# Retiming of the first attention pass (row maxima of the next head group) within the twelve score steps of the current group

A Trainium2 kernel in raw Bass, reviewed for correctness before it was run.

## The reference

~~~python
import numpy as np
import jax
import jax.numpy as jnp
def _softmax(x, axis=-1):
    return jax.nn.softmax(x, axis=axis)
def _gelu(x):
    return jax.nn.gelu(x, approximate=True)
def _silu(x):
    return jax.nn.silu(x)
def _sigmoid(x):
    return jax.nn.sigmoid(x)
def _layernorm(x, axis=-1, eps=1e-05):
    m = jnp.mean(x, axis=axis, keepdims=True)
    v = jnp.var(x, axis=axis, keepdims=True)
    return (x - m) / jnp.sqrt(v + eps)
def _scatter_add(tgt, idx, src, axis=0):
    return tgt.at[idx].add(src)
def _segment_sum(src, seg, n):
    return jax.ops.segment_sum(src, seg, n)
kernel_name = 'mk_adaln_d1_jaxref_r4_3edea1'
def setup_inputs(seed: int=0):
    np.random.seed(seed)
    _w = jnp.asarray
    def _L0_attn_setup():
        import jax, jax.numpy as jnp
        import numpy as np
        N_HEAD = 16
        W_SCALE = 0.02
        key = jax.random.key(seed)
        ks = jax.random.split(key, 9)
        B, T, C = (4, 512, 256)
        x = jax.random.normal(ks[0], (B, T, C), dtype=jnp.float32)
        def w(k):
            return jax.random.normal(k, (C, C), dtype=jnp.float32) * W_SCALE
        return {'x': x, 'Wq': w(ks[1]), 'bq': jnp.zeros((C,), jnp.float32), 'Wk': w(ks[2]), 'bk': jnp.zeros((C,), jnp.float32), 'Wv': w(ks[3]), 'bv': jnp.zeros((C,), jnp.float32), 'Wp': w(ks[4]), 'bp': jnp.zeros((C,), jnp.float32)}
    _L0_attn_in = _L0_attn_setup()
    def _L0_ffn_setup():
        import jax, jax.numpy as jnp
        import numpy as np
        DIM = 256
        DEPTH = 2
        HEADS = 8
        DIM_HEAD = 64
        WINDOW = 128
        INNER = HEADS * DIM_HEAD
        HID = int(DIM * 4 * 2 / 3)
        B, N = (2, 2048)
        QK_SCALE = 8.0
        def shift_token(t):
            t1, t2 = jnp.split(t, 2, axis=-1)
            t2 = jnp.pad(t2, ((0, 0), (1, 0), (0, 0)))[:, :-1]
            return jnp.concatenate([t1, t2], axis=-1)
        def l2norm(t):
            return t / jnp.clip(jnp.linalg.norm(t, axis=-1, keepdims=True), 1e-12)
        def rotate_half(x):
            x1, x2 = jnp.split(x, 2, axis=-1)
            return jnp.concatenate([-x2, x1], axis=-1)
        def rotary_xpos(q, k):
            n = q.shape[-2]
            half_idx = jnp.arange(0, DIM_HEAD, 2, dtype=jnp.float32)
            inv_freq = 1.0 / 10000.0 ** (half_idx / DIM_HEAD)
            t = jnp.arange(n, dtype=jnp.float32)
            freqs = t[:, None] * inv_freq[None, :]
            freqs = jnp.concatenate([freqs, freqs], axis=-1)
            base = (half_idx + 0.4 * DIM_HEAD) / (1.4 * DIM_HEAD)
            power = (t - n // 2) / float(WINDOW // 2)
            scale = base[None, :] ** power[:, None]
            scale = jnp.concatenate([scale, scale], axis=-1)
            cos, sin = (jnp.cos(freqs), jnp.sin(freqs))
            q = q * cos * scale + rotate_half(q) * sin * scale
            k = k * cos / scale + rotate_half(k) * sin / scale
            return (q, k)
        def local_attention(q, k, v):
            b, h, n, d = q.shape
            w = n // WINDOW
            bq = q.reshape(b, h, w, WINDOW, d) * QK_SCALE
            bk = k.reshape(b, h, w, WINDOW, d)
            bv = v.reshape(b, h, w, WINDOW, d)
            def look_around(t):
                p = jnp.pad(t, ((0, 0), (0, 0), (1, 0), (0, 0), (0, 0)))
                return jnp.concatenate([p[:, :, :w], p[:, :, 1:]], axis=3)
            bk, bv = (look_around(bk), look_around(bv))
            bt = jnp.arange(n).reshape(w, WINDOW)
            btp = jnp.pad(bt, ((1, 0), (0, 0)), constant_values=-1)
            btk = jnp.concatenate([btp[:w], btp[1:]], axis=1)
            sim = jnp.einsum('bhwid,bhwjd->bhwij', bq, bk)
            i = bt[:, :, None]
            j = btk[:, None, :]
            mask = (i < j) | (i > j + WINDOW) | (j == -1)
            sim = jnp.where(mask, -jnp.finfo(sim.dtype).max, sim)
            attn = jax.nn.softmax(sim, axis=-1)
            out = jnp.einsum('bhwij,bhwjd->bhwid', attn, bv)
            return out.reshape(b, h, n, d)
        def _layer(x, wqkv, qs, ksc, wo, lg, lb, w1, b1, w2, b2):
            b, n, _ = x.shape
            h = shift_token(x)
            qkv = h @ wqkv
            q, k, v = jnp.split(qkv, 3, axis=-1)
            to_heads = lambda t: t.reshape(b, n, HEADS, DIM_HEAD).transpose(0, 2, 1, 3)
            q, k, v = (to_heads(q), to_heads(k), to_heads(v))
            q = l2norm(q) * qs
            k = l2norm(k) * ksc
            q, k = rotary_xpos(q, k)
            o = local_attention(q, k, v)
            o = o.transpose(0, 2, 1, 3).reshape(b, n, INNER)
            x = x + o @ wo
            h = shift_token(x)
            mu = h.mean(-1, keepdims=True)
            var = h.var(-1, keepdims=True)
            h = (h - mu) / jnp.sqrt(var + 1e-05) * lg + lb
            h = h @ w1 + b1
            a, g = jnp.split(h, 2, axis=-1)
            h = a * jax.nn.gelu(g, approximate=False)
            x = x + h @ w2 + b2
            return x
        key = jax.random.key(seed)
        ks = jax.random.split(key, 6)
        return {'x': jax.random.normal(ks[0], (B, N, DIM), jnp.float32), 'wqkv': jax.random.normal(ks[1], (DEPTH, DIM, 3 * INNER), jnp.float32) * 0.02, 'q_scale': jnp.ones((DEPTH, DIM_HEAD), jnp.float32), 'k_scale': jnp.ones((DEPTH, DIM_HEAD), jnp.float32), 'wo': jax.random.normal(ks[2], (DEPTH, INNER, DIM), jnp.float32) * 0.02, 'ln_g': jnp.ones((DEPTH, DIM), jnp.float32), 'ln_b': jnp.zeros((DEPTH, DIM), jnp.float32), 'w1': jax.random.normal(ks[3], (DEPTH, DIM, 2 * HID), jnp.float32) * 0.02, 'b1': jnp.zeros((DEPTH, 2 * HID), jnp.float32), 'w2': jax.random.normal(ks[4], (DEPTH, HID, DIM), jnp.float32) * 0.02, 'b2': jnp.zeros((DEPTH, DIM), jnp.float32)}
    _L0_ffn_in = _L0_ffn_setup()
    _L0_c = _w((lambda *s: np.random.randn(*s).astype(np.float32) * 0.05)(8, 256))
    _L0_wmod = _w((lambda *s: np.random.randn(*s).astype(np.float32) * 0.05)(256, 6 * 256) * 256 ** (-0.5))
    _d = {'L0_attn_x': _L0_attn_in['x'], 'L0_attn_Wq': _L0_attn_in['Wq'], 'L0_attn_bq': _L0_attn_in['bq'], 'L0_attn_Wk': _L0_attn_in['Wk'], 'L0_attn_bk': _L0_attn_in['bk'], 'L0_attn_Wv': _L0_attn_in['Wv'], 'L0_attn_bv': _L0_attn_in['bv'], 'L0_attn_Wp': _L0_attn_in['Wp'], 'L0_attn_bp': _L0_attn_in['bp'], 'L0_ffn_wqkv': _L0_ffn_in['wqkv'], 'L0_ffn_q_scale': _L0_ffn_in['q_scale'], 'L0_ffn_k_scale': _L0_ffn_in['k_scale'], 'L0_ffn_wo': _L0_ffn_in['wo'], 'L0_ffn_ln_g': _L0_ffn_in['ln_g'], 'L0_ffn_ln_b': _L0_ffn_in['ln_b'], 'L0_ffn_w1': _L0_ffn_in['w1'], 'L0_ffn_b1': _L0_ffn_in['b1'], 'L0_ffn_w2': _L0_ffn_in['w2'], 'L0_ffn_b2': _L0_ffn_in['b2'], 'L0_c': _L0_c, 'L0_wmod': _L0_wmod}
    _x0 = _d['L0_attn_x']
    _d['L0_attn_x'] = jax.random.normal(jax.random.fold_in(jax.random.key(seed), 1), (8, 1024, 256), dtype=_x0.dtype)
    del _x0
    return _d
def reference(L0_attn_x, L0_attn_Wq, L0_attn_bq, L0_attn_Wk, L0_attn_bk, L0_attn_Wv, L0_attn_bv, L0_attn_Wp, L0_attn_bp, L0_ffn_wqkv, L0_ffn_q_scale, L0_ffn_k_scale, L0_ffn_wo, L0_ffn_ln_g, L0_ffn_ln_b, L0_ffn_w1, L0_ffn_b1, L0_ffn_w2, L0_ffn_b2, L0_c, L0_wmod):
    def _L0_attn_ref(x, Wq, bq, Wk, bk, Wv, bv, Wp, bp):
        import jax, jax.numpy as jnp
        import numpy as np
        N_HEAD = 16
        W_SCALE = 0.02
        B, T, C = x.shape
        H = N_HEAD
        d = C // H
        def heads(W, b):
            return (jnp.einsum('btc,cd->btd', x, W) + b).reshape(B, T, H, d).transpose(0, 2, 1, 3)
        q = heads(Wq, bq)
        k = heads(Wk, bk)
        v = heads(Wv, bv)
        scale = 1.0 / jnp.sqrt(jnp.asarray(d, x.dtype))
        att = jnp.einsum('bhtd,bhsd->bhts', q, k) * scale
        causal = jnp.tril(jnp.ones((T, T), dtype=bool))
        att = jnp.where(causal[None, None, :, :], att, jnp.asarray(-jnp.inf, att.dtype))
        att = jax.nn.softmax(att, axis=-1)
        y = jnp.einsum('bhts,bhsd->bhtd', att, v)
        y = y.transpose(0, 2, 1, 3).reshape(B, T, C)
        y = jnp.einsum('btc,cd->btd', y, Wp) + bp
        return y
    def _L0_ffn_ref(x, wqkv, q_scale, k_scale, wo, ln_g, ln_b, w1, b1, w2, b2):
        import jax, jax.numpy as jnp
        import numpy as np
        DIM = 256
        DEPTH = 2
        HEADS = 8
        DIM_HEAD = 64
        WINDOW = 128
        INNER = HEADS * DIM_HEAD
        HID = int(DIM * 4 * 2 / 3)
        B, N = (2, 2048)
        QK_SCALE = 8.0
        def shift_token(t):
            t1, t2 = jnp.split(t, 2, axis=-1)
            t2 = jnp.pad(t2, ((0, 0), (1, 0), (0, 0)))[:, :-1]
            return jnp.concatenate([t1, t2], axis=-1)
        def l2norm(t):
            return t / jnp.clip(jnp.linalg.norm(t, axis=-1, keepdims=True), 1e-12)
        def rotate_half(x):
            x1, x2 = jnp.split(x, 2, axis=-1)
            return jnp.concatenate([-x2, x1], axis=-1)
        def rotary_xpos(q, k):
            n = q.shape[-2]
            half_idx = jnp.arange(0, DIM_HEAD, 2, dtype=jnp.float32)
            inv_freq = 1.0 / 10000.0 ** (half_idx / DIM_HEAD)
            t = jnp.arange(n, dtype=jnp.float32)
            freqs = t[:, None] * inv_freq[None, :]
            freqs = jnp.concatenate([freqs, freqs], axis=-1)
            base = (half_idx + 0.4 * DIM_HEAD) / (1.4 * DIM_HEAD)
            power = (t - n // 2) / float(WINDOW // 2)
            scale = base[None, :] ** power[:, None]
            scale = jnp.concatenate([scale, scale], axis=-1)
            cos, sin = (jnp.cos(freqs), jnp.sin(freqs))
            q = q * cos * scale + rotate_half(q) * sin * scale
            k = k * cos / scale + rotate_half(k) * sin / scale
            return (q, k)
        def local_attention(q, k, v):
            b, h, n, d = q.shape
            w = n // WINDOW
            bq = q.reshape(b, h, w, WINDOW, d) * QK_SCALE
            bk = k.reshape(b, h, w, WINDOW, d)
            bv = v.reshape(b, h, w, WINDOW, d)
            def look_around(t):
                p = jnp.pad(t, ((0, 0), (0, 0), (1, 0), (0, 0), (0, 0)))
                return jnp.concatenate([p[:, :, :w], p[:, :, 1:]], axis=3)
            bk, bv = (look_around(bk), look_around(bv))
            bt = jnp.arange(n).reshape(w, WINDOW)
            btp = jnp.pad(bt, ((1, 0), (0, 0)), constant_values=-1)
            btk = jnp.concatenate([btp[:w], btp[1:]], axis=1)
            sim = jnp.einsum('bhwid,bhwjd->bhwij', bq, bk)
            i = bt[:, :, None]
            j = btk[:, None, :]
            mask = (i < j) | (i > j + WINDOW) | (j == -1)
            sim = jnp.where(mask, -jnp.finfo(sim.dtype).max, sim)
            attn = jax.nn.softmax(sim, axis=-1)
            out = jnp.einsum('bhwij,bhwjd->bhwid', attn, bv)
            return out.reshape(b, h, n, d)
        def _layer(x, wqkv, qs, ksc, wo, lg, lb, w1, b1, w2, b2):
            b, n, _ = x.shape
            h = shift_token(x)
            qkv = h @ wqkv
            q, k, v = jnp.split(qkv, 3, axis=-1)
            to_heads = lambda t: t.reshape(b, n, HEADS, DIM_HEAD).transpose(0, 2, 1, 3)
            q, k, v = (to_heads(q), to_heads(k), to_heads(v))
            q = l2norm(q) * qs
            k = l2norm(k) * ksc
            q, k = rotary_xpos(q, k)
            o = local_attention(q, k, v)
            o = o.transpose(0, 2, 1, 3).reshape(b, n, INNER)
            x = x + o @ wo
            h = shift_token(x)
            mu = h.mean(-1, keepdims=True)
            var = h.var(-1, keepdims=True)
            h = (h - mu) / jnp.sqrt(var + 1e-05) * lg + lb
            h = h @ w1 + b1
            a, g = jnp.split(h, 2, axis=-1)
            h = a * jax.nn.gelu(g, approximate=False)
            x = x + h @ w2 + b2
            return x
        for l in range(DEPTH):
            x = _layer(x, wqkv[l], q_scale[l], k_scale[l], wo[l], ln_g[l], ln_b[l], w1[l], b1[l], w2[l], b2[l])
        return x
    x = L0_attn_x
    mod = (_silu(L0_c) @ L0_wmod).reshape(L0_c.shape[0], 6, 1, -1)
    sa, ca, ga, sb, cb, gb = (mod[:, 0], mod[:, 1], mod[:, 2], mod[:, 3], mod[:, 4], mod[:, 5])
    ga = (2 * (ga >= 0) - 1) * jnp.maximum(jnp.abs(ga), 0.25)
    gb = (2 * (gb >= 0) - 1) * jnp.maximum(jnp.abs(gb), 0.25)
    h = _layernorm(x, axis=-1) * (1 + ca) + sa
    x = x + ga * _L0_attn_ref(h, L0_attn_Wq, L0_attn_bq, L0_attn_Wk, L0_attn_bk, L0_attn_Wv, L0_attn_bv, L0_attn_Wp, L0_attn_bp)
    h = _layernorm(x, axis=-1) * (1 + cb) + sb
    x = x + gb * _L0_ffn_ref(h, L0_ffn_wqkv, L0_ffn_q_scale, L0_ffn_k_scale, L0_ffn_wo, L0_ffn_ln_g, L0_ffn_ln_b, L0_ffn_w1, L0_ffn_b1, L0_ffn_w2, L0_ffn_b2)
    return x
_drawn_inputs = setup_inputs
def setup_inputs(seed=0):
    import zlib
    import numpy as np
    out = dict(_drawn_inputs(seed))
    spreads = {'L0_attn_bq': (0.0, 0.8),
     'L0_attn_bk': (0.0, 2.0),
     'L0_attn_bv': (0.0, 0.8),
     'L0_attn_bp': (0.0, 0.317),
     'L0_ffn_q_scale': (1.0, 0.6),
     'L0_ffn_k_scale': (1.0, 0.6),
     'L0_ffn_ln_g': (1.0, 0.6),
     'L0_ffn_ln_b': (0.0, 0.8),
     'L0_ffn_b1': (0.0, 0.8),
     'L0_ffn_b2': (0.0, 0.746)}
    factors = {'L0_attn_Wq': 8.0,
     'L0_attn_Wk': 8.0,
     'L0_attn_Wv': 8.0,
     'L0_attn_Wp': 6.661,
     'L0_ffn_wqkv': 6.849,
     'L0_ffn_wo': 6.74,
     'L0_ffn_w1': 4.769,
     'L0_ffn_w2': 4.75}
    for name, (base, spread) in spreads.items():
        noise = np.random.default_rng([zlib.crc32(name.encode()), seed]).standard_normal(out[name].shape)
        drawn = base * np.exp(spread * noise) if base else spread * noise
        out[name] = jnp.asarray(drawn.astype(out[name].dtype))
    for name, factor in factors.items():
        out[name] = (out[name] * factor).astype(out[name].dtype)
    return out
~~~

## The kernel before

This version passed the check below.

Parts that the change does not touch are left out, as marked.

~~~python
from contextlib import ExitStack
import numpy as np
import concourse.bass as bass
from concourse import mybir
F32 = mybir.dt.float32
F32R = mybir.dt.float32r
BF16 = mybir.dt.bfloat16
I32 = mybir.dt.int32
ALU = mybir.AluOpType
ACT = mybir.ActivationFunctionType
AX = mybir.AxisListType
P = 128
B, T, C = 8, 1024, 256
TB = T // P
CK = C // P
NMOD = 6
LN_EPS = 1e-5
MASKED = -1e30
H1, D1 = 16, C // 16
G1 = H1 // 4
TERMS_Q = (0, 0, 1, 1, 0, 2)
TERMS_K = (0, 1, 0, 1, 2, 0)
KROWS = len(TERMS_Q) * D1
MROWS = KROWS + 3
VW = 32
def clear(nc, sems):
    with nc.Block() as block:
        @block.gpsimd
        def _(pool):
            for s in sems:
                pool.sem_clear(s)
class Semaphores:
    def __init__(self, nc, ctx):
        self.nc, self.ctx, self.all, self.signals = nc, ctx, [], []
    def enter_context(self, s):
        self.all.append(self.ctx.enter_context(s))
        return self.all[-1]
def prime(nc, signals):
    with nc.Block() as block:
        @block.gpsimd
        def _(pool):
            for s in signals:
                pool.sem_inc(s.sem, s.at(0, 0))
class Signal:
    def __init__(self, sems, nc, name, per, by=1):
        self.sem, self.per, self.by, self.seen = sems.enter_context(nc.semaphore(name)), per, by, 0
        sems.signals.append(self)
    def at(self, i, n):
        return i * (self.per * self.by) + ((self.per + n) * self.by + 1)
    def before(self, i, n):
        return self.at(i, n - self.per)
class Chain(Signal):
    def start(self, eng, i):
        self.eng, self.i, self.seen = eng, i, 0
    def step(self, ins):
        self.seen += 1
        ins.then_inc(self.sem, 1)
        self.eng.wait_ge(self.sem, self.at(self.i, self.seen))
    def end(self):
        assert self.seen == self.per, (self.seen, self.per)
def seed_rsqrt(eng, chain, y, v):
    bits_y, bits_v = y.bitcast(I32), v.bitcast(I32)
    chain.step(eng.tensor_scalar(bits_y, bits_v, 1, None, ALU.logical_shift_right))
    chain.step(eng.tensor_scalar(bits_y, bits_y, -1, 0x5f3759df, ALU.mult, ALU.add))
def newton_rsqrt(eng, chain, y, v, tmp):
    chain.step(eng.tensor_tensor(tmp, y, y, ALU.mult))
    chain.step(eng.scalar_tensor_tensor(out=tmp, in0=tmp, scalar=-0.5, in1=v, op0=ALU.mult, op1=ALU.mult))
    return eng.scalar_tensor_tensor(out=y, in0=tmp, scalar=1.5, in1=y, op0=ALU.add, op1=ALU.mult)
def modulation_stage(nc, sems, c_in, wmod, mod_dram):
    with ExitStack() as ctx:
        sb = lambda name, shape, dt=F32: ctx.enter_context(nc.sbuf_tensor(name, shape, dt))
        ps = lambda name, shape, dt=F32: ctx.enter_context(nc.psum_tensor(name, shape, dt))
        cond = sb("m_cond", [B, C])
        grown = sb("m_grown", [B, C])
        silu = sb("m_silu", [B, C])
        silu_t = sb("m_silu_t", [P, CK, B])
        w = sb("m_w", [P, CK, NMOD * C])
        mod = sb("m_mod", [B, NMOD, C])
        size = sb("m_size", [B, 2, C])
        sign = sb("m_sign", [B, 2, C])
        ident = sb("m_ident", [B, B])
        pt = ps("m_pt", [P, CK, B])
        pm = ps("m_pm", [B, NMOD // 2, 2 * C])
        loaded = sems.enter_context(nc.semaphore("m_loaded"))
        w_loaded = sems.enter_context(nc.semaphore("m_w_loaded"))
        ident_made = sems.enter_context(nc.semaphore("m_ident_made"))
        exp_done = sems.enter_context(nc.semaphore("m_exp_done"))
        turned = sems.enter_context(nc.semaphore("m_turned"))
        silu_done = sems.enter_context(nc.semaphore("m_silu_done"))
        silu_t_done = sems.enter_context(nc.semaphore("m_silu_t_done"))
        product = sems.enter_context(nc.semaphore("m_product"))
        rows_done = sems.enter_context(nc.semaphore("m_rows_done"))
        stored = sems.enter_context(nc.semaphore("m_stored"))
        steps = Chain(sems, nc, "m_steps", 9)
        prime(nc, sems.signals)
        block = ctx.enter_context(nc.Block())
        @block.sync
        def _(sp):
            sp.dma_start(cond[:, :], c_in).then_inc(loaded, 16)
            sp.dma_start(w[:, :, :], wmod.rearrange("(k p) n -> p k n", p=P)).then_inc(w_loaded, 16)
            sp.wait_ge(rows_done, 1)
            sp.dma_start(mod_dram, mod[:, :, :]).then_inc(stored, 16)
            sp.wait_ge(stored, 16)
        @block.gpsimd
        def _(pool):
            pool.memset(ident[:, :], 0.0).then_inc(ident_made, 1)
            pool.wait_ge(ident_made, 1)
            pool.affine_select(out=ident[:, :], in_=ident[:, :], compare_op=ALU.not_equal, fill=1.0,
                               base=0, pattern=[[-1, B]], channel_multiplier=1).then_inc(ident_made, 1)
        @block.scalar
        def _(act):
            act.wait_ge(loaded, 16)
            act.activation(grown[:, :], cond[:, :], ACT.Exp, scale=-1.0).then_inc(exp_done, 1)
        @block.tensor
        def _(pe):
            pe.wait_ge(ident_made, 2)
            pe.wait_ge(silu_done, 1)
            for k in range(CK):
                mm = pe.transpose(pt[:, k, :], silu[:, k * P:(k + 1) * P], ident[:, :])
            mm.then_inc(turned, 1)
            pe.wait_ge(silu_t_done, 1)
            pe.wait_ge(w_loaded, 16)
            for j in range(NMOD // 2):
                for k in range(CK):
                    mm = pe.matmul(pm[:, j, :], silu_t[:, k, :], w[:, k, j * 2 * C:(j + 1) * 2 * C],
                                   start=(k == 0), stop=(k == CK - 1))
            mm.then_inc(product, 1)
        @block.vector
        def _(dve):
            steps.start(dve, 0)
            dve.wait_ge(exp_done, 1)
            steps.step(dve.tensor_scalar(grown[:, :], grown[:, :], 1.0, None, ALU.add))
            steps.step(dve.reciprocal(grown[:, :], grown[:, :]))
            dve.tensor_tensor(silu[:, :], cond[:, :], grown[:, :], ALU.mult).then_inc(silu_done, 1)
            dve.wait_ge(turned, 1)
            dve.tensor_copy(silu_t[:, :, :], pt[:, :, :]).then_inc(silu_t_done, 1)
            dve.wait_ge(product, 1)
            raw = pm[:, :, :].rearrange("b j (r c) -> b (j r) c", r=2)
            steps.step(dve.tensor_copy(mod[:, :, :], raw))
            scales, gates = mod[:, 1:5:3, :], mod[:, 2:6:3, :]
            steps.step(dve.tensor_scalar(scales, scales, 1.0, None, ALU.add))
            steps.step(dve.scalar_tensor_tensor(out=size[:, :, :], in0=gates, scalar=-1.0, in1=gates,
                                                op0=ALU.mult, op1=ALU.max))
            steps.step(dve.tensor_scalar(size[:, :, :], size[:, :, :], 0.25, None, ALU.max))
            steps.step(dve.tensor_scalar(sign[:, :, :], gates, 0.0, 2.0, ALU.is_ge, ALU.mult))
            steps.step(dve.tensor_scalar(sign[:, :, :], sign[:, :, :], 1.0, None, ALU.subtract))
            steps.step(dve.tensor_tensor(gates, size[:, :, :], sign[:, :, :], ALU.mult))
            steps.end()
            dve.tensor_copy(cond[:, 0:1], mod[:, 0, 0:1]).then_inc(rows_done, 1)
def score_steps():
    return [(half, s) for half in range(2) for s in range(4 * half + 4)]
STEPS1 = score_steps()
NSTEP = len(STEPS1)
RING_FILLS = ([("s2", g, n, pair) for g in range(G1) for n in range(NSTEP) for pair in range(2)]
              + [("yT", c) for c in range(CK)] + [("wp", p) for p in range(2)])
RING_AT = {fill: n for n, fill in enumerate(RING_FILLS)}
MATRICES = (0, CK, 1, CK + 1)
PREP_FILLS = [("xT", c) for c in range(CK)] + [("qk", m) for m in MATRICES] + [("v", p) for p in range(2)]
PREP_AT = {fill: n for n, fill in enumerate(PREP_FILLS)}
assert len(RING_FILLS) % 2 == 0 and len(PREP_FILLS) % 2 == 0
LAST = G1 - 1
UNITS = [(h, t, piece) for t in range(TB) for h in range(4) for piece in range(t // 4 + 1)]
NUNIT = len(UNITS)
PAIRED = TB // 2
UNIT_COLS = PAIRED + 2 * (TB - PAIRED)
def unit_col(t, piece):
    return t if t < PAIRED else PAIRED + 2 * (t - PAIRED) + piece
PASS1_AT = {1: (2, 5, 11), 2: (0, 4, 11), 3: (0, 5, 10), 0: (3, 6, 11)}
def units_in(g, n):
    start, rate, _ = PASS1_AT[g]
    n = max(n - start, -1) if n >= start else -1
    return range(min(NUNIT, rate * n), min(NUNIT, rate * (n + 1))) if n >= 0 else range(0)
AT_COPY0, AT_TURN0, AT_COPY1, AT_TURN1 = 4, 6, 0, 1
def attention_stage(nc, sems, x_in, w_in, b_in, mod_dram, x1_dram, f_dram, parts_dram, turns):
    with ExitStack() as ctx:
        sb = lambda name, shape, dt=F32: ctx.enter_context(nc.sbuf_tensor(name, shape, dt))
        ps = lambda name, shape, dt=F32: ctx.enter_context(nc.psum_tensor(name, shape, dt))
        sig = lambda name, per, by=1: Signal(sems, nc, name, per, by)
        plain = lambda name: sems.enter_context(nc.semaphore(name))
        NW = 4
        w_hi = sb("a_w_hi", [P, CK, NW, C], F32R)
        w_lo = sb("a_w_lo", [P, CK, NW, C], F32R)
        b_qk = sb("a_b_qk", [P, 2, CK])
        b_v = sb("a_b_v", [P, C])
        b_p = sb("a_b_p", [P, C])
        gate_bp = sb("a_gate_bp", [P, 1, C])
        ident = sb("a_ident", [P, P])
        ident_bf = sb("a_ident_bf", [P, P], BF16)
        mask_ts = sb("a_mask_ts", [P, P], BF16)
        mask_st = sb("a_mask_st", [P, P], BF16)
        mod_in = sb("a_mod_in", [P, 2, C])
        modb = sb("a_modb", [P, NMOD - 3, C])
        xl = sb("a_xl", [P, TB, C])
        x1 = sb("a_x1", [P, TB, C])
        stats = sb("a_stats", [P, TB, 6])
        aggr = sb("a_aggr", [P, TB, 2])
        rstd = sb("a_rstd", [P, TB])
        var = sb("a_var", [P, TB])
        var_tmp = sb("a_var_tmp", [P, TB])
        h_hi = sb("a_h_hi", [P, CK, T], F32R)
        h_lo = sb("a_h_lo", [P, CK, T], F32R)
        qk = sb("a_qk", [P, 2 * CK, T])
        qk_part = sb("a_qk_part", [P, 2, 3, T], BF16)
        q_st = sb("a_q_st", [MROWS, H1, T], BF16)
        k_st = sb("a_k_st", [MROWS, H1, T], BF16)
        v_t = sb("a_v_t", [P, TB, H1, VW])
        e_t = sb("a_e_t", [P, 2, 4, 512])
        w_raw = e_t[:, :, :, :].rearrange("p a b (c n) -> p (a b c) n", n=C)[:, 0:CK * NW, :]\
            .rearrange("p (k w) n -> p k w n", k=CK)
        mx = sb("a_mx", [P, 4, UNIT_COLS])
        mx_neg = sb("a_mx_neg", [P, 4, UNIT_COLS])
        nm = sb("a_nm", [P, 4, TB])
        m_rest = sb("a_m_rest", [4 * TB, P])
        m_part = sb("a_m_part", [4 * TB, 3, P], BF16)
        o_un = sb("a_o_un", [P, 512])
        o_rec = sb("a_o_rec", [P, 4, 4])
        y = sb("a_y", [P, TB, C])
        ring = [ps(f"a_ring{n}", [P, 1024]) for n in range(2)]
        unit = [ps(f"a_unit{n}", [P, 512]) for n in range(2)]
        outp = ps("a_outp", [P, 512])
        misc = ps("a_misc", [P, 512])
        NR, NU, NPREP = len(RING_FILLS), LAST * NUNIT, len(PREP_FILLS)
        NT = len(TERMS_Q)
        w_loaded = plain("a_w_loaded")
        const_made = plain("a_const_made")
        hi_split = plain("a_w_hi_split")
        lo_split = plain("a_w_lo_split")
        x_loaded = sig("a_x_loaded", 1, 16)
        mod_in_loaded = sig("a_mod_in_loaded", 1, 16)
        x_normed = sig("a_x_normed", 1)
        x_scaled = sig("a_x_scaled", 1)
        h_ready = sig("a_h_ready", 1)
        prep_full = [sig(f"a_prep_full{n}", NPREP // 2) for n in range(2)]
        prep_read = [sig(f"a_prep_read{n}", NPREP // 2) for n in range(2)]
        xT_hi = sig("a_xT_hi", CK)
        part0_done = sig("a_part0_done", 2 * CK)
        rest_done = sig("a_rest_done", 2 * CK)
        part1_done = sig("a_part1_done", 2 * CK)
        qk_split = sig("a_qk_split", 2 * CK)
        parts_stored = [sig(f"a_parts_stored{n}", CK, 16) for n in range(2)]
        stacks_loaded = [sig(f"a_stacks_loaded{g}", 2 * NT, 16) for g in range(G1)]
        unit0_full = [sig(f"a_unit0_full{n}", NUNIT // 2) for n in range(2)]
        unit0_read = [sig(f"a_unit0_read{n}", NUNIT // 2) for n in range(2)]
        nm_done = [sig(f"a_nm_done{g}", 1) for g in range(G1)]
        max_turned = [sig(f"a_max_turned{g}", 1) for g in range(G1)]
        max_taken = [sig(f"a_max_taken{g}", 1) for g in range(G1)]
        max_split = [sig(f"a_max_split{g}", 1) for g in range(G1)]
        max_loaded = [sig(f"a_max_loaded{g}", MROWS - KROWS, 16) for g in range(G1)]
        mod_loaded = sig("a_mod_loaded", 1, 16)
        xr_loaded = sig("a_xr_loaded", 1, 16)
        ring_full = [sig(f"a_ring_full{n}", NR // 2) for n in range(2)]
        ring_read = [sig(f"a_ring_read{n}", NR // 2) for n in range(2)]
        unit_full = [sig(f"a_unit_full{n}", NU // 2) for n in range(2)]
        unit_read = [sig(f"a_unit_read{n}", NU // 2) for n in range(2)]
        out_turned = sig("a_out_turned", 2 * G1)
        out_taken = sig("a_out_taken", 2 * G1)
        out_read = sig("a_out_read", 2 * G1)
        yT_hi = sig("a_yT_hi", CK)
        values_met = sig("a_values_met", G1 * NSTEP)
        biased = sig("a_biased", 1)
        x1_done = sig("a_x1_done", 2)
        x1_normed = sig("a_x1_normed", 1)
        f_done = sig("a_f_done", 1)
        x1_stored = sig("a_x1_stored", 1, 16)
        f_stored = sig("a_f_stored", 1, 16)
        NORM_STEPS, MAXIMA_STEPS = 14, 5
        lead_steps = Chain(sems, nc, "a_lead_steps", NORM_STEPS + MAXIMA_STEPS)
        dve_steps = Chain(sems, nc, "a_dve_steps", 2 * NORM_STEPS + G1 * MAXIMA_STEPS + 2 * G1)
        pool_steps = Chain(sems, nc, "a_pool_steps", 2)
        prime(nc, sems.signals)
        block = ctx.enter_context(nc.Block())
        def ring_slot(fill):
            at, full, read = ((PREP_AT, prep_full, prep_read) if fill in PREP_AT else (RING_AT, ring_full, ring_read))
            n = at[fill]
            return ring[n % 2], full[n % 2], read[n % 2], n // 2
        def unit_slot(g, u):
            n = u if g == 0 else (g - 1) * NUNIT + u
            full, read = (unit0_full, unit0_read) if g == 0 else (unit_full, unit_read)
            return unit[n % 2], full[n % 2], read[n % 2], n // 2
        def loop(eng, body):
            if turns == 1:
                body(0)
            else:
                with eng.Fori(0, turns) as i:
                    body(i)
        rows_of = lambda dram, i: dram[i].rearrange("(t p) c -> p t c", p=P)
        mod_rows = lambda i, lo, hi: mod_dram[i, lo:hi, :].rearrange("r c -> (r c)").partition_broadcast(P)
        @block.sync
        def _(sp):
            sp.dma_start(xl[:, :, :], rows_of(x_in, 0)).then_inc(x_loaded.sem, 16)
            sp.dma_start(mod_in[:, :, :].rearrange("p r c -> p (r c)"), mod_rows(0, 0, 2)).then_inc(mod_in_loaded.sem, 16)
            for n in range(NW):
                sp.dma_start(w_raw[:, :, n, :], w_in[n].rearrange("(k p) n -> p k n", p=P)).then_inc(w_loaded, 16)
            with nc.allow_non_contiguous_dma(reason="the biases of q and k go one to a partition"):
                for n in range(2):
                    sp.dma_start(b_qk[:, n, :], b_in[n].rearrange("(m p) -> p m", p=P)).then_inc(w_loaded, 16)
            sp.dma_start(b_v[:, :], b_in[2].partition_broadcast(P)).then_inc(w_loaded, 16)
            sp.dma_start(b_p[:, :], b_in[3].partition_broadcast(P)).then_inc(w_loaded, 16)
            def store_parts(j, ahead):
                m, stored = MATRICES[j], parts_stored[j % 2]
                sp.wait_ge(qk_split.sem, qk_split.at(ahead, j + 1))
                sp.dma_start(parts_dram[m // CK][:, (m % CK) * P:(m % CK + 1) * P, :].rearrange("j p t -> p j t"),
                             qk_part[:, j % 2, :, :]).then_inc(stored.sem, 16)
            def load_stacks(g, ahead):
                for n in range(2):
                    sp.wait_ge(parts_stored[n].sem, parts_stored[n].at(ahead, 1 + g // (G1 // CK)))
                for st, terms, w in ((q_st, TERMS_Q, 0), (k_st, TERMS_K, 1)):
                    for j, part in enumerate(terms):
                        sp.dma_start(st[j * D1:(j + 1) * D1, 4 * g:4 * g + 4, :],
                                     parts_dram[w][part, 4 * g * D1:(4 * g + 4) * D1, :]
                                     .rearrange("(h d) t -> d h t", d=D1)).then_inc(stacks_loaded[g].sem, 16)
            def pass_maxima(g, i):
                sp.wait_ge(max_split[g].sem, max_split[g].at(i, 1))
                for j in range(MROWS - KROWS):
                    sp.dma_start(q_st[KROWS + j:KROWS + j + 1, 4 * g:4 * g + 4, :]
                                 .rearrange("j h (r t) -> j (h r) t", t=P), m_part[:, j, :])\
                      .then_inc(max_loaded[g].sem, 16)
            for j in range(2 * CK):
                store_parts(j, 0)
            for g in range(G1):
                load_stacks(g, 0)
            pass_maxima(0, 0)
            def body(i):
                nxt = 0 if turns == 1 else (i + 1) % turns
                sp.wait_ge(f_done.sem, f_done.at(i, 0))
                sp.dma_start(modb[:, :, :].rearrange("p r c -> p (r c)"), mod_rows(i, 2, NMOD - 1))\
                  .then_inc(mod_loaded.sem, 16)
                sp.dma_start(xl[:, :, :], rows_of(x_in, nxt)).then_inc(x_loaded.sem, 16)
                sp.dma_start(mod_in[:, :, :].rearrange("p r c -> p (r c)"), mod_rows(nxt, 0, 2))\
                  .then_inc(mod_in_loaded.sem, 16)
                sp.wait_ge(x1_stored.sem, x1_stored.at(i, 0))
                sp.dma_start(x1[:, :, :], rows_of(x_in, i)).then_inc(xr_loaded.sem, 16)
                pass_maxima(1, i)
                pass_maxima(2, i)
                store_parts(0, i + 1)
                store_parts(1, i + 1)
                load_stacks(0, i + 1)
                load_stacks(1, i + 1)
                store_parts(2, i + 1)
                store_parts(3, i + 1)
                pass_maxima(3, i)
                pass_maxima(0, i + 1)
                load_stacks(2, i + 1)
                load_stacks(LAST, i + 1)
                sp.wait_ge(x1_done.sem, x1_done.at(i, 2))
                sp.dma_start(rows_of(x1_dram, i), x1[:, :, :]).then_inc(x1_stored.sem, 16)
                sp.wait_ge(f_done.sem, f_done.at(i, 1))
                sp.dma_start(rows_of(f_dram, i), y[:, :, :]).then_inc(f_stored.sem, 16)
            loop(sp, body)
            sp.wait_ge(f_stored.sem, f_stored.at(turns, 0))
            sp.wait_ge(x1_stored.sem, x1_stored.at(turns, 0))
            sp.wait_ge(x_loaded.sem, x_loaded.at(turns, 1))
            sp.wait_ge(mod_in_loaded.sem, mod_in_loaded.at(turns, 1))
            sp.wait_ge(max_loaded[0].sem, max_loaded[0].at(turns, MROWS - KROWS))
            for g in range(G1):
                sp.wait_ge(stacks_loaded[g].sem, stacks_loaded[g].at(turns, 2 * NT))
        @block.gpsimd
        def _(pool):
            pool.memset(ident[:, :], 0.0).then_inc(const_made, 1)
            pool.memset(ident_bf[:, :], 0.0).then_inc(const_made, 1)
            pool.memset(mask_ts[:, :], 0.0).then_inc(const_made, 1)
            pool.memset(mask_st[:, :], 0.0).then_inc(const_made, 1)
            pool.memset(v_t[:, :, :, D1:VW], 0.0).then_inc(const_made, 1)
            pool.wait_ge(const_made, 5)
            pool.memset(v_t[:, :, :, D1:D1 + 1], 1.0).then_inc(const_made, 1)
            pool.wait_ge(const_made, 6)
            pool.memset(k_st[KROWS:MROWS, :, :], 1.0).then_inc(const_made, 1)
            pool.wait_ge(const_made, 7)
# ... lines 369 to 464 left out
        def _(pe):
            pe.wait_ge(const_made, 11)
            pe.wait_ge(lo_split, 1)
            def program(i, ahead, lead=False):
# ... lines 469 to 589 left out
                for g in range(G1):
# ... lines 591 to 596 left out
                    for n in range(NSTEP):
# ... lines 598 to 612 left out
                        if n == AT_TURN1 and g > 0:
                            turn_output(g - 1, 1)
                        if n == PASS1_AT[nxt][2]:
                            turn_maxima(nxt)
                meet_values(LAST, NSTEP - 1)
# ... lines 618 to 632 left out
        def _(dve):
# ... lines 634 to 636 left out
            def program(i, ahead, chain, lead=False):
# ... lines 638 to 737 left out
                for g in range(G1):
# ... lines 739 to 741 left out
                    for n in range(NSTEP):
# ... lines 743 to 767 left out
                        if n == AT_TURN0:
                            if g == 0:
                                dve.wait_ge(f_stored.sem, f_stored.at(i, 0))
                            divide_output(g, 0)
                        if n == PASS1_AT[nxt][2]:
                            maxima(nxt)
                copy_output(LAST, 1)
# ... lines 775 to 795 left out
NWIN = T // WIN
PAIRS = H2 // 2
NPP = NWIN * PAIRS
INNER = H2 * D2
HID = C * 4 * 2 // 3
HK = -(-HID // P)
HPAD = HK * P
HLAST = HID - (HK - 1) * P
QK_SCALE = 8.0
NORM_MIN = 1e-12
UNIT = 2
UT = UNIT * WIN
NU = NWIN // UNIT
FIRST = -6
TURN_LAG = 3
MEET_LAG = TURN_LAG + 1
OUT_LAG = MEET_LAG + 1
E_RING = TURN_LAG + 1
K_RING = 3
# ... lines 815 to 821 left out
STEPS = NPP + OUT_LAG
F_LATER = FIRST + 3
# ... lines 824 to 845 left out
MLP_AT = plan_mlp()
# ... lines 847 to 874 left out
FILLS = plan_fills()
FILL_AT = {f: (name, n, sum(1 for x in fills[:n] if x[0] != "oT"))
           for name, fills in FILLS.items() for n, f in enumerate(fills)}
def layer_stage(nc, sems, pre, f_in, f_out, tables, wqkv, qs, ks, wo, lg, lb, w1, b1, w2, b2, mod_dram, x1_dram, turns,
                final):
    with ExitStack() as ctx:
        sb = lambda name, shape, dt=F32: ctx.enter_context(nc.sbuf_tensor(f"{pre}_{name}", shape, dt))
        ps = lambda name, shape, dt=F32: ctx.enter_context(nc.psum_tensor(f"{pre}_{name}", shape, dt))
        sig = lambda name, per, by=1: Signal(sems, nc, f"{pre}_{name}", per, by)
        plain = lambda name: sems.enter_context(nc.semaphore(f"{pre}_{name}"))
# ... lines 885 to 1005 left out
        NSMALL = 4 + 2 + 2 + 4 + 1
# ... lines 1007 to 1627 left out
_INS = (["L0_attn_x", "L0_c", "L0_wmod"] + ["L0_attn_W" + n for n in "qkvp"] + ["L0_attn_b" + n for n in "qkvp"]
        + ["L0_ffn_" + n for n in ("wqkv", "q_scale", "k_scale", "wo", "ln_g", "ln_b", "w1", "b1", "w2", "b2")])
DEPTH = 2
# ... lines 1631 to 1635 left out
def build(nc, ins, tables, out, turns=B):
    scratch = lambda name, shape, dt=F32: nc.dram_tensor(name, shape, dt, kind="Internal").ap()
# ... lines 1638 to 1651 left out
def kernel(**inputs):
# ... lines 1653 to 1656 left out
    for name in _INS:
        arrays[f"in_{name}"] = np.ascontiguousarray(inputs[name])
        ins[name] = nc.dram_tensor(f"in_{name}", arrays[f"in_{name}"].shape, F32, kind="ExternalInput").ap()
    arrays["rotary_tables"] = rotary_tables()
    tables = nc.dram_tensor("rotary_tables", (4, T, D2), F32, kind="ExternalInput").ap()
    out = nc.dram_tensor("out_0", (B, T, C), F32, kind="ExternalOutput").ap()
# ... lines 1663 to 1666 left out
~~~

## The change

The attention stage computes the row maxima of the next head group while the current group runs its twelve score steps. The change starts that pass earlier for groups 1 and 0 and runs it at six units a step for every group. Its maxima are therefore turned, split and sent into the stacked queries well before the next group needs them. The aim is to hide the transpose, split and DMA latency of the maxima instead of stalling at the group boundary.

~~~diff
--- before.py
+++ after.py
@@ -164,9 +164,9 @@
 PAIRED = TB // 2
 UNIT_COLS = PAIRED + 2 * (TB - PAIRED)
 def unit_col(t, piece):
     return t if t < PAIRED else PAIRED + 2 * (t - PAIRED) + piece
-PASS1_AT = {1: (2, 5, 11), 2: (0, 4, 11), 3: (0, 5, 10), 0: (3, 6, 11)}
+PASS1_AT = {1: (0, 6, 8), 2: (0, 6, 8), 3: (0, 6, 8), 0: (2, 6, 10)}
 def units_in(g, n):
     start, rate, _ = PASS1_AT[g]
     n = max(n - start, -1) if n >= start else -1
     return range(min(NUNIT, rate * n), min(NUNIT, rate * (n + 1))) if n >= 0 else range(0)
~~~

## The check

The check is the build for the chip, then a run in the instruction-level simulator with its race detector on. The run must end, and the outputs must be finite and agree with the reference within bounds. The ways it can end:

A. it passes
B. a data race: two accesses to the same memory (SBUF, PSUM or DRAM) that nothing orders, a PSUM bank conflict among them
C. a semaphore race: a wait that different increments can meet, or an increment or clear that is not ordered with a wait and can change what the wait sees
D. deadlock or hang: instructions wait on each other for ever, whether the build finds the cycle, the simulator stops, or the run times out
E. NaN or inf turns up in an output or on the way
F. wrong values: finite, but they differ from the reference by more than the check allows
G. a read of memory that was never written or still holds another tile's data, or an access out of bounds
H. the build refuses the kernel: no space, an operand or instruction that the hardware rules do not allow, or a check of the builder such as low-precision accumulation
I. the chip stops the program with an error

## The review, before the run

**Counts.** `UNITS` has 4·4·1 + 4·4·2 = 48 entries, and `NSTEP` is 4 + 8 = 12. At rate 6, eight steps cover 48 units. Groups 1, 2 and 3 run in steps 0..7 and turn at 8. Group 0 runs in steps 2..9 and turns at 10. Every unit is issued exactly once and before its turn, so the `unit0_*`, `unit_*` and `nm_done` totals are unchanged.

**Unit banks.** Two `unit` banks alternate, and 48 is even, so parity holds across groups. The `unit0` and `unit` counters share banks. Reads of one family should still precede writes of the other, because the turn appears to wait for `nm_done`, which follows all reductions on the vector queue. That order does not depend on the step number.

**`misc` and `outp`.** Output copy and turn stay at 4, 6, 0 and 1. Maxima at 8 or 10 still fall after `AT_TURN0 = 6` and before `AT_TURN1` of the next group. The relative order on both engines is the same as before.

**Deadlock.** `turn_maxima` and `maxima` move together, since both test `PASS1_AT[nxt][2]`. Sync needs `max_split[1]`, `max_split[2]`, then next-batch splits, then `max_split[3]` and `max_split[0]`. Moving the maxima earlier only satisfies those waits sooner. The newly occupied steps are 0 and 1 of group 0 and step 2 of group 3. A cycle there would need a mismatched order between tensor and vector code that is not shown.

**`m_part`.** It is single-buffered. The order of the groups on the vector engine and on sync is unchanged, so any wait on the previous group's `max_loaded` still resolves.

**`q_st` and `k_st`, the doubtful place.** These are single-buffered across batch elements. `load_stacks(g, ahead)` waits only on `parts_stored`, which says the source is in DRAM. It has no wait saying that the tensor engine has finished reading the destination. Protection against overwriting comes only from where the call sits in the sync queue.

For the last group that queue reads `pass_maxima(0, i + 1)`, `load_stacks(2, i + 1)`, `load_stacks(LAST, i + 1)`. The only recent gate is `sp.wait_ge(max_split[g].sem, ...)` for group 0. That signal descends from `max_turned[0]`, raised by the tensor engine in `turn_maxima(0)` during group 3.

- Before: the turn was at step 11, at the end of the step body and after the last scores of group 3. Matmuls complete in program order (the Trainium skill, "TensorE: Matmul & The Clock Gate"), so `max_split[0]` implied that every group-3 score read was done.
- After: the turn is at step 10. Step 11, which is (half 1, s = 7), is still to be issued. Its matmuls read heads 12..15 of `q_st`, columns 512..1023, and of `k_st`, columns 896..1023.

`load_stacks(LAST, i + 1)` writes `st[j * D1:(j + 1) * D1, 4 * g:4 * g + 4, :]` with g = 3. Those are the same heads and all 1024 columns, for the next batch element. Nothing in the sync body waits for the step-11 matmuls: `x1_done` and `f_done` come after the loads. The `parts_stored` waits were already met before group 3, because `pass_maxima(3, i)` sits behind all four `store_parts`.

One escape would be scores issued a step ahead. The trailing `meet_values(LAST, NSTEP - 1)` argues against it: values lag by one step, so the scores of step 11 belong to step 11.

A similar margin shrinks for `load_stacks(1, i + 1)`. `pass_maxima(2, i)` used to imply the end of group 1 and now implies only step 8. That case also depends on where the next batch's `qk_split` falls, which is not shown. Groups 0 and 2 are gated by later groups and are safe.

**Values.** The twelve loads of group 2 are queued ahead of those of group 3, so the late matmuls may well finish in time and the numbers may come out right. The missing order is still visible to a race detector. Shapes, dtypes and numerics are untouched.

**Least trusted:** `0: (2, 6, 10)` together with `load_stacks(LAST, i + 1)`.

Chances: A 8%, B 83%, C 1%, D 4%, E 1%, F 2%, G 1%, H 0%, I 0%.

Forecast: B.

## The result

The version failed with a data race.

~~~text
RaceCondition: Single-core race (core 0)
WRITE(a_q_st) without proper synchronization with prior op READ(a_q_st) which is PE instruction #1114, but this WRITE is only synchronized with PE instructions through #1113. The current op is SDMA packets on HWDGE queue of SP (qSPDynamicHW) engines 0,1,2,3,4,5,6,7,8,9,10,11,12,13,14,15 (#124 on engine 0).
Prior Instruction I-3066 :  PE Matmult wait:S[a_ring_read0]>=R[PE_tmp_3063] out=[dt.float32@a_ring0_set:[[1024, 128], [1, 128]]] in=[dt.bfloat16@a_q_st_set+13184:[[16384, 99], [1, 128]], dt.bfloat16@a_k_st_set+13184:[[16384, 99], [1, 128]]] start_tensor_calc=True stop_tensor_calc=False tile_size=(128, 128) tile_position=(0, 0) 
Current Instruction I-457 :  SP DMACopy wait:S[a_parts_stored1]>=R[SP_tmp_439] out=[dt.bfloat16@a_q_st_set+12288:[[16384, 16], [1024, 4], [1, 1024]]] in=[dt.bfloat16@parts_q_set+196608:[[1024, 16], [16384, 4], [1, 1024]]] queue=qSPDynamicHW mode=Copy oob_is_err=True cce_op=AluOpType.bypass single_packet=False ant_dge_precooked=True  update:S[a_stacks_loaded3]+=16
~~~

## The repair

A later version passed the same check. Against the failing version:

~~~diff
--- before.py
+++ after.py
@@ -159,19 +159,19 @@
 PREP_AT = {fill: n for n, fill in enumerate(PREP_FILLS)}
 assert len(RING_FILLS) % 2 == 0 and len(PREP_FILLS) % 2 == 0
 LAST = G1 - 1
 UNITS = [(h, t, piece) for t in range(TB) for h in range(4) for piece in range(t // 4 + 1)]
 NUNIT = len(UNITS)
 PAIRED = TB // 2
 UNIT_COLS = PAIRED + 2 * (TB - PAIRED)
 def unit_col(t, piece):
     return t if t < PAIRED else PAIRED + 2 * (t - PAIRED) + piece
-PASS1_AT = {1: (0, 6, 8), 2: (0, 6, 8), 3: (0, 6, 8), 0: (2, 6, 10)}
+PASS1_AT = {1: (0, 6, 8), 2: (0, 6, 8), 3: (0, 6, 8), 0: (3, 6, 11)}
 def units_in(g, n):
     start, rate, _ = PASS1_AT[g]
     n = max(n - start, -1) if n >= start else -1
     return range(min(NUNIT, rate * n), min(NUNIT, rate * (n + 1))) if n >= 0 else range(0)
 AT_COPY0, AT_TURN0, AT_COPY1, AT_TURN1 = 4, 6, 0, 1
 def attention_stage(nc, sems, x_in, w_in, b_in, mod_dram, x1_dram, f_dram, parts_dram, turns):
     with ExitStack() as ctx:
         sb = lambda name, shape, dt=F32: ctx.enter_context(nc.sbuf_tensor(name, shape, dt))
         ps = lambda name, shape, dt=F32: ctx.enter_context(nc.psum_tensor(name, shape, dt))
~~~

## Why

The fault is the third number in `0: (2, 6, 10)`. It sets the step at whose end the tensor engine calls `turn_maxima(0)`, through `if n == PASS1_AT[nxt][2]:`. The pass for group 0 of the next batch runs during group 3, so this call sits in the tensor engine's program for group 3.

Ahead of its loads for group 3, the sync queue has no direct wait that says the tensor engine has finished with heads 12..15 of `q_st`. Near the end of its body it runs `pass_maxima(0, i + 1)`, `load_stacks(2, i + 1)`, `load_stacks(LAST, i + 1)`. `load_stacks` itself waits only for `parts_stored`, which covers the source in DRAM. The one late link to the tensor engine is `sp.wait_ge(max_split[g].sem, max_split[g].at(i, 1))` for group 0. By the signal names that split follows `max_turned[0]`; the lines between are left out.

With the turn at step 11, the last step, that chain covered every score matmul of group 3. With the turn at step 10 it stops short of step 11.

The message fits number for number:

- The write starts at `a_q_st_set+12288`. One head is 1024 elements, so this is head 12. It covers partitions 0..15, four heads and 1024 columns, and it updates `a_stacks_loaded3`. Its source offset 196608 is 192 rows of 1024, and 4·3·16 = 192. This is the first load of `load_stacks(LAST, ...)`: the q stack, j = 0.
- The read starts at `a_q_st_set+13184`, and 13184 − 12288 = 896. It covers head 12, 99 partitions (`MROWS` = 6·16 + 3) and columns 896..1023. The stationary and moving operands have the same offset, so the key block is 896 / 128 = 7.
- `score_steps()` has s = 7 only in the second half, at index 4 + 7 = 11. The unordered matmul belongs to step 11.
- It waits on `a_ring_read0` and reads head 12, which fits the first score matmul of that step. "Only synchronized with PE instructions through #1113" against #1114 then fits a chain that ends with the turn at the end of step 10. Instruction #1113 is not printed, so that identity is inferred.

The twelve group-2 loads queued just before raised no report. Their heads, 8..11, are read in group 2, which precedes the turn in group 3.

The repair changes one entry, `0: (3, 6, 11)`. The third number is what cures the fault. The turn comes after the score matmuls of step 11 in the tensor engine's program, so `max_split[0]` once more implies that every group-3 read is done. This restores a real order and does not merely quiet the detector. The order is still implicit, carried by the place of a call. A direct wait in the sync queue for the last score step of group 3 before `load_stacks(LAST, i + 1)` would state it openly (not run).

The first number, 2 to 3, only moves the units, from steps 2..9 to steps 3..10. Nothing in the reported race depends on it. `0: (2, 6, 11)` would separate the two (not run).

The entries `(0, 6, 8)` for groups 1, 2 and 3 stay in the version that passed, so the retiming of those groups is not the fault. In particular `load_stacks(1, i + 1)` behind the earlier turn of group 2 is ordered well enough for the check. What gives that order is not shown (the `qk_split` waits of `store_parts` stand between, but the places of those splits are left out), nor is the batch trip on which the detector fired.

## On a chip

Nothing in the code would hold the DMA back on a chip either, so it could overwrite heads 12..15 with the next batch's queries and keys while step 11 still reads them, giving wrong attention output without an error. The Trainium skill's architecture page ("Trainium Architecture — The Big Picture") says engines run independently and unsynchronised access to the same memory is a real hazard. Whether the timing would ever let it happen is not shown: the maxima's split and fifteen queued DMAs come between.

## The review in hindsight

The review was right in letter and in place. The deciding step was to ask what `load_stacks` waits for about its destination, find nothing, and then trace what `max_split[0]` implies: "After: the turn is at step 10. Step 11, which is (half 1, s = 7), is still to be issued." The offsets in the message point to exactly that step and to `load_stacks(LAST, i + 1)`.

Two details were loose. The review gave the step-11 reads of `q_st` as "columns 512..1023"; the reported matmul reads only 896..1023. It also said "The `parts_stored` waits were already met before group 3". For the last two `store_parts`, queue order shows only that they were issued before `pass_maxima(3, i)`, hence that their `qk_split` waits had passed. Those two stores could still be in flight when `pass_maxima(3, i)` is issued. Neither changes the argument, since those stores do not depend on step 11.

The second suspicion, `load_stacks(1, i + 1)`, was left open for want of the lines. The repaired version keeps `2: (0, 6, 8)` and passes, which settles it for the check.

## What to carry to other kernels

When a signal is moved earlier in an engine's program, list everything its waiters learn from it beyond its own data, because a wait may also be the only proof that earlier reads of some other buffer are done. For each DMA that refills a single buffer, look for a wait that covers the last reader of the destination; a wait on the source does not by itself show that. If the cover comes only from call order, work out with step indices which reads fall after the signal's new place.
